# A change to a kernel

A Trainium2 kernel in raw Bass. Each change is traced through the code before it is run; then its result is given, and at the end why.

## The inputs

From the reference program:

~~~python
kernel_name = 'mk_gps_d2_gnn_r8_3b41a7'
~~~

The reference program's inputs, by name, type and shape:

~~~text
x: float32 [1250, 512]
src: int32 [20000]
dst: int32 [20000]
L0_gnn_W_self: float32 [512, 512]
L0_gnn_W_neigh: float32 [512, 512]
L0_gnn_bias: float32 [512]
L0_gnn_gamma: float32 [512]
L0_gnn_beta: float32 [512]
L0_mix_W_v: float32 [512, 512]
L0_mix_W_theta: float32 [512, 512]
L0_ffn_Wq: float32 [512, 1024]
L0_ffn_bq: float32 [1024]
L0_ffn_keys: float32 [8, 2, 256, 64]
L0_ffn_w_down: float32 [65536, 512]
L0_ffn_w_up: float32 [65536, 512]
L1_gnn_W_qkv: float32 [1536, 512]
L1_gnn_b_qkv: float32 [1536]
L1_gnn_W_ff: float32 [512, 512]
L1_gnn_b_ff: float32 [512]
L1_mix_w_qkv: float32 [1536, 512]
L1_mix_w_out: float32 [512, 512]
L1_mix_b_out: float32 [512]
L1_ffn_gw1: float32 [512, 256]
L1_ffn_gb1: float32 [256]
L1_ffn_gw2: float32 [256, 8]
L1_ffn_gb2: float32 [8]
L1_ffn_we1: float32 [8, 512, 1024]
L1_ffn_be1: float32 [8, 1024]
L1_ffn_we2: float32 [8, 1024, 512]
L1_ffn_be2: float32 [8, 512]
~~~

## The kernel

This version passes the check below. Parts that the changes do not touch are left out, as marked.

~~~python
from contextlib import ExitStack
import concourse.bass as bass
from concourse import mybir
F32 = mybir.dt.float32
F32R = mybir.dt.float32r
BF16 = mybir.dt.bfloat16
F16 = mybir.dt.float16
I32 = mybir.dt.int32
U32 = mybir.dt.uint32
U16 = mybir.dt.uint16
ALU = mybir.AluOpType
ACT = mybir.ActivationFunctionType
AX = mybir.AxisListType.X
P = 128
N = 1250
NT = -(-N // P)
NP = NT * P
TAIL = N - (NT - 1) * P
D = 512
KC = D // P
E = 20000
EPAIR = 250
EC = EPAIR // 2
NG = E // EPAIR
HEADS = 8
NKEYS = 256
TOPK = 8
EXP = 8
HID = 1024
HC = HID // P
SPLIT = 4
EPS = 1e-5
NEG = -1e30
CHUNKS = [(0, 512), (512, 512), (1024, 256)]
class Core:
    def __init__(self, nc, ctx, ins, out):
        self.nc, self.ctx, self.ins, self.out = nc, ctx, ins, out
        self.x = ctx.enter_context(nc.sbuf_tensor("x_rows", [P, NT, D], F32))
        self.xnT = ctx.enter_context(nc.sbuf_tensor("xnT", [P, KC, NP], F32))
        self.ident = ctx.enter_context(nc.sbuf_tensor("ident", [P, P], F32))
        self.shares = nc.dram_tensor("edge_shares", (NT, P, NT, P), F32, kind="Internal").ap()
        self.qk_parts = nc.dram_tensor("qk_parts", (2 * HEADS, 2, D // HEADS, NP), F32, kind="Internal").ap()
# ... lines 43 to 50 stand in the diff
        self.live.append(self.nc.alloc_semaphore(name=name))
        return self.live[-1]
    def end_stage(self):
        self.nc.clear_and_free_semaphores(self.live)
        self.live, self.passed = [], None
        self.nc.all_engine_barrier()
class RowStats:
    def __init__(self, c, st, tag):
        sb = lambda n, s: st.enter_context(c.nc.sbuf_tensor(tag + n, s, F32))
        self.c, self.stats, self.mv, self.rstd = c, sb("stats", [P, NT, 6]), sb("mv", [P, NT, 2]), sb("rstd", [P, NT])
        self.root = sb("root", [P, NT])
        self.s_mv, self.s_root = c.sem(tag + "moments"), c.sem(tag + "root")
    def moments(self, dve, part):
# ... lines 64 to 71 left out
        dve.wait_ge(self.s_root, part + 1)
        dve.reciprocal(self.rstd[:, lo:hi], self.root[:, lo:hi])
        dve.drain()
    def roots(self, act):
        for part, (lo, hi) in enumerate(((0, SPLIT), (SPLIT, NT))):
            act.wait_ge(self.s_mv, part + 1)
# ... lines 78 to 81 left out
def wait_alone(c, eng, sem, value):
    eng.wait_ge(sem, value)
    if c.passed is None:
        c.stage += 1
        c.passed = c.sem(f"passed{c.stage}")
    eng.sem_inc(c.passed, 1)
def column(t):
    return bass.ds(t * P, P)
def stage_prepare(c, keep, ahead):
    nc, ins = c.nc, c.ins
    neigh, kv = keep
    ws, keys, bias, gamma = ahead
    with ExitStack() as st:
        sb = lambda n, s, d=F32: st.enter_context(nc.sbuf_tensor(n, s, d))
        ps = lambda n, s: st.enter_context(nc.psum_tensor(n, s, F32))
        wv, wth, wn = sb("wv", [P, KC, D]), sb("wth", [P, KC, D]), sb("wn", [P, KC, D])
        rows, beta = sb("rows", [P, 2, D]), sb("beta", [P, D])
# ... lines 99 to 104 left out
        shifted = sb("shifted", [EC, 2, 2 * NG])
# ... lines 106 to 109 left out
        node_i, node_id = sb("node_i", [P, NP], I32), sb("node_id", [P, NP], F16)
        zero = sb("zero", [P, D], BF16)
        hot_dst, hot_src = sb("hot_dst", [EC, 2, 4, P], BF16), sb("hot_src", [EC, 2, 4, NP], BF16)
        cnt16, share, shareT = sb("cnt16", [P, 2, NP], U16), sb("share", [P, NP]), sb("shareT", [P, NT, P])
        deg, rdeg = sb("deg", [P, 2]), sb("rdeg", [P, 2])
        psB, psT = ps("psB", [P, 6, D]), ps("psT", [P, 2, D])
# ... lines 116 to 119 left out
        s = {n: c.sem("p_" + n) for n in names}
        block = st.enter_context(nc.Block())
# ... lines 122 to 124 left out
        def _(sp):
            sp.dma_start(edge_i[:, 0, :], ins["src"].rearrange("(g e) -> g e", g=NG)).then_inc(s["edges_in"], 16)
            sp.dma_start(edge_i[:, 1, :], ins["dst"].rearrange("(g e) -> g e", g=NG)).then_inc(s["edges_in"], 16)
            for name, lo, hi in (("x0", 0, SPLIT), ("x", SPLIT, NT - 1)):
                sp.dma_start(c.x[:, lo:hi, :], ins["x"][lo * P:hi * P, :].rearrange("(t p) d -> p t d", p=P)).then_inc(s[name], 16)
            sp.wait_ge(s["tail"], 1)
            sp.dma_start(c.x[0:TAIL, NT - 1, :], ins["x"][(NT - 1) * P:N, :]).then_inc(s["x"], 16)
            for w, name in ((wv, "W_vT"), (wth, "W_thetaT"), (wn, "W_neighT")):
                sp.dma_start(w[:, :, :], ins[name].rearrange("(k p) n -> p k n", p=P)).then_inc(s["w"], 16)
            sp.dma_start(beta[:, :], ins["beta"].partition_broadcast(P)).then_inc(s["w"], 16)
            sp.dma_start(ws[:, :, :], ins["W_selfT"].rearrange("(k p) n -> p k n", p=P)).then_inc(s["ahead"], 16)
            for dst, name in ((bias, "bias"), (gamma, "gamma")):
                sp.dma_start(dst[:, :], ins[name].partition_broadcast(P)).then_inc(s["ahead"], 16)
            for i in range(2):
                sp.dma_start(keys[64 * i:64 * i + 64, :, :], ins["keysT"][i]).then_inc(s["ahead"], 16)
            with sp.Fori(0, NT // 2) as j:
                for b in range(2):
                    t = j * 2 + b
                    sp.wait_ge(s["cnt_out"], j * 2 + (b + 1))
                    sp.dma_start(c.counts[bass.ds(t, 1), :, :].rearrange("a p n -> p (a n)"), cnt16[:, b, :]).then_inc(s[f"stored{b}"], 16)
                    wait_alone(c, sp, s["turned_out"], j * 6 + (3 * b + 3))
                    sp.dma_start(c.shares[bass.ds(t, 1), :, :, :].rearrange("u p a n -> p (u a) n"), shareT[:, :, :]).then_inc(s["kept"], 16)
            for b in range(2):
                sp.wait_ge(s[f"stored{b}"], 8 * NT)
            sp.wait_ge(s["kept"], 16 * NT)
            sp.wait_ge(s["ahead"], 80)
        @block.gpsimd
        def _(pool):
            pool.memset(c.x[96:P, NT - 1, :], 0.0).then_inc(s["tail"], 1)
            pool.wait_ge(s["tail"], 1)
            pool.memset(c.ident[:, :], 0.0).then_inc(s["id0"], 1)
            pool.wait_ge(s["id0"], 1)
            pool.affine_select(out=c.ident[:, :], in_=c.ident[:, :], compare_op=ALU.not_equal, fill=1.0,
                               base=0, pattern=[[-1, P]], channel_multiplier=1).then_inc(s["id"], 1)
            pool.memset(ones[:, :], 1.0).then_inc(s["ones"], 1)
            pool.memset(zero[:, :], 0.0).then_inc(s["zero"], 1)
            pool.iota(group_i[:, :], pattern=[[1, NG]], base=0, channel_multiplier=0).then_inc(s["const"], 1)
            pool.iota(tile_i[:, :], pattern=[[P, NT]], base=0, channel_multiplier=0).then_inc(s["const"], 1)
            pool.iota(node_i[:, :], pattern=[[1, NP]], base=0, channel_multiplier=0).then_inc(s["const"], 1)
            pool.wait_ge(s["const"], 3)
            pool.tensor_copy(group_id[:, :], group_i[:, :]).then_inc(s["const"], 1)
            pool.tensor_copy(tile_lo[:, :], tile_i[:, :]).then_inc(s["const"], 1)
            pool.tensor_copy(node_id[:, :], node_i[:, :]).then_inc(s["const"], 1)
        @block.vector
        def _(dve):
# ... lines 170 to 233 left out
            def one_hots(t, b):
                first = dve.value_load(bounds[0:1, bass.ds(t, 1)], min_val=0, max_val=NG - 1)
                many = dve.value_load(bounds[0:1, bass.ds(t + NT, 1)], min_val=1, max_val=NG // 2)
                before = dve.snap(done[b])
# ... lines 238 to 240 left out
                with dve.Fori(0, many) as i:
                    for j in range(4):
                        at = bass.ds(first + i * 2 + j // 2, 1)
# ... lines 244 to 262 left out
        def _(act):
# ... lines 264 to 279 left out
            def turned(t):
# ... lines 281 to 313 left out
        def _(pe):
# ... lines 315 to 372 left out
            def count(t, b):
                many = pe.value_load(bounds[0:1, bass.ds(t + NT, 1)], min_val=1, max_val=NG // 2)
                before = pe.snap(done[b])
# ... lines 376 to 413 left out
RING = 16
STEPS = HEADS // 2
PRODUCTS = 2 * KC + NT
def stage_layer0(c, keep, ahead):
    nc, ins = c.nc, c.ins
    neigh, kv = keep
    ws, keys, bias, gamma = ahead
    with ExitStack() as st:
        sb = lambda n, s, d=F32: st.enter_context(nc.sbuf_tensor("m_" + n, s, d))
        ps = lambda n, s: st.enter_context(nc.psum_tensor("m_" + n, s, F32))
        ring = sb("ring", [P, RING, 2 * D])
        wq, bq = sb("wq", [P, KC, HEADS * P]), sb("bq", [P, HEADS])
        share, h_sum = sb("share", [P, NT, P]), sb("h_sum", [P, D])
# ... lines 427 to 432 left out
        top, top_at = sb("top", [P, 2, 2, TOPK]), sb("top_at", [P, 2, 2, TOPK], U32)
# ... lines 434 to 438 left out
        lowest, expo, total = sb("lowest", [P, HEADS]), sb("expo", [P, HEADS, TOPK]), sb("total", [P, HEADS])
        inner, part, rtotal = sb("inner", [P, 2, TOPK]), sb("part", [P, 2, TOPK]), sb("rtotal", [P, 2])
# ... lines 441 to 445 left out
        block = st.enter_context(nc.Block())
        last_pair = NT * STEPS - 1
        @block.sync
        def _(sp):
            sp.dma_start(share[:, :, :], c.shares[0].rearrange("p a n -> p a n")).then_inc(s["share_in"], 16)
            sp.dma_start(wq[:, :, :], ins["Wq"].rearrange("(k p) n -> p k n", p=P)).then_inc(s["w"], 16)
            sp.dma_start(bq[:, :], ins["bqT"]).then_inc(s["w"], 16)
            for t in range(1, NT):
                sp.wait_ge(s["layer"], t)
                sp.dma_start(share[:, :, :], c.shares[t].rearrange("p a n -> p a n")).then_inc(s["share_in"], 16)
        @block.gpsimd
        def _(pool):
            pool.iota(number_i[:, :], pattern=[[1, TOPK]], base=0, channel_multiplier=0).then_inc(s["number0"], 1)
            pool.wait_ge(s["number0"], 1)
            pool.tensor_copy(number[:, :], number_i[:, :]).then_inc(s["number"], 1)
            for t in range(NT):
                for h in range(HEADS):
                    if h % 2 == 0:
                        pool.wait_ge(s["found"], t * STEPS + h // 2 + 1)
                    for k in range(TOPK):
                        nth = (t * HEADS + h) * TOPK + k
                        slot = nth % RING
                        if nth >= RING:
                            pool.wait_ge(s["slot_free"], nth - RING + 1)
                        pool.indirect_dma_start(ring[:, slot, :], None, ins["table"],
                                                bass.IndirectOffsetOnAxis(rows_at[:, h, k:k + 1], 0)).then_inc(s_land[slot], 16)
# ... lines 472 to 515 left out
        def use(dve, t, h):
            b = h % 2
            for k in range(TOPK):
                nth = (t * HEADS + h) * TOPK + k
                slot = nth % RING
# ... lines 521 to 720 left out
        sb = lambda n, s: st.enter_context(c.nc.sbuf_tensor(n, s, F32))
        keep = sb("neigh", [P, NT, D]), sb("kv", [P, KC, D])
        ahead = sb("ws", [P, KC, D]), sb("keys", [P, HEADS, NKEYS]), sb("bias", [P, D]), sb("gamma", [P, D])
# ... lines 724 to 727 left out
PAIRS = HEADS // 2
def chunked(w):
    return w.rearrange("(k p) n -> p k n", p=P)
def transposed_norm(c, tag, ahead):
    nc = c.nc
    with ExitStack() as st:
        norm = RowStats(c, st, tag)
        rows = st.enter_context(nc.sbuf_tensor(tag + "rows", [P, 2, D], F32))
        psT = st.enter_context(nc.psum_tensor(tag + "psT", [P, 2, D], F32))
        s_rows, s_tr, s_out, s_ahead = (c.sem(tag + n) for n in ("rows_ready", "turned", "stored", "ahead"))
        block = st.enter_context(nc.Block())
        @block.sync
        def _(sp):
            for dst, src in ahead:
                sp.dma_start(dst, src).then_inc(s_ahead, 16)
            sp.wait_ge(s_ahead, 16 * len(ahead))
        @block.vector
        def _(dve):
            norm.moments(dve, 0)
            for b in range(2):
                norm.normalise(dve, b, rows[:, b, :]).then_inc(s_rows, 1)
            norm.moments(dve, 1)
            with dve.Fori(1, NT // 2) as j:
                for b in range(2):
                    dve.wait_ge(s_tr, j * 2 + b)
                    norm.normalise(dve, j * 2 + b, rows[:, b, :]).then_inc(s_rows, 1)
        @block.tensor
        def _(pe):
            pe.sem_inc(s_tr, 1)
            pe.sem_inc(s_out, 1)
            with pe.Fori(0, NT // 2) as j:
                for b in range(2):
                    pe.wait_ge(s_rows, j * 2 + (b + 1))
                    pe.wait_ge(s_out, j * 2 + b)
                    for k in range(KC):
                        mm = pe.transpose(psT[:, b, k * P:(k + 1) * P], rows[:, b, k * P:(k + 1) * P], c.ident[:, :])
                    mm.then_inc(s_tr, 1)
        @block.scalar
        def _(act):
            norm.roots(act)
            with act.Fori(0, NT // 2) as j:
                for b in range(2):
                    wait_alone(c, act, s_tr, j * 2 + (b + 2))
                    act.activation(c.xnT[:, :, column(j * 2 + b)], psT[:, b, :].rearrange("p (k n) -> p k n", k=KC),
                                   ACT.Copy).then_inc(s_out, 1)
def stage_token_mix(c, mix, weights, ahead):
    nc, ins = c.nc, c.ins
    with ExitStack() as st:
        sb = lambda n, s, d=F32: st.enter_context(nc.sbuf_tensor("t_" + n, s, d))
        ps = lambda n, s: st.enter_context(nc.psum_tensor("t_" + n, s, F32))
# ... lines 778 to 788 left out
        block = st.enter_context(nc.Block())
        @block.sync
        def _(sp):
            for dst, src in ahead:
                sp.dma_start(dst, src).then_inc(s["ahead"], 16)
            sp.wait_ge(s["ahead"], 16 * len(ahead))
        @block.gpsimd
        def _(pool):
            pool.memset(kq[:, :, :], 0.0).then_inc(s["kq0"], 1)
            pool.memset(kT[:, :, N:NP], 0.0).then_inc(s["pad"], 1)
# ... lines 799 to 914 left out
def stage_projections(c, v, w, mix):
    nc, ins = c.nc, c.ins
    with ExitStack() as st:
        sb = lambda n, s, d=F32: st.enter_context(nc.sbuf_tensor("p3_" + n, s, d))
        ps = lambda n, s: st.enter_context(nc.psum_tensor("p3_" + n, s, F32))
# ... lines 920 to 926 left out
        block = st.enter_context(nc.Block())
# ... lines 928 to 954 left out
        def _(pool):
            pool.memset(tiny[:, :], 1e-30).then_inc(s["tiny"], 1)
# ... lines 957 to 980 left out
        def _(act):
# ... lines 982 to 988 left out
            for i in range(2 * PAIRS):
# ... lines 990 to 992 left out
                bias, scale = (bq8[:, i:i + 1], 64 ** -0.5) if i < PAIRS else (bqk[:, i:i + 1], 1.0)
                act.activation(full[:, i % 2, :], psP[:, i % 2, :, :].rearrange("p a n -> p (a n)")[:, 0:NP], ACT.Identity,
                               bias=bias, scale=scale).then_inc(s["full"], 1)
# ... lines 996 to 999 left out
        def _(dve):
# ... lines 1001 to 1019 left out
            for t in range(NT):
# ... lines 1021 to 1023 left out
                rows = v_row[:, t % 2, :].rearrange("p (h d) -> p h d", h=HEADS)
# ... lines 1025 to 1032 left out
def stage_edge_attention(c, v, msg, ahead):
    nc = c.nc
    with ExitStack() as st:
        sb = lambda n, s, d=F32: st.enter_context(nc.sbuf_tensor("a_" + n, s, d))
        ps = lambda n, s: st.enter_context(nc.psum_tensor("a_" + n, s, F32))
# ... lines 1038 to 1041 left out
        both, fold = sb("both", [P, 2, P]), sb("fold", [P, 64])
# ... lines 1043 to 1046 left out
        block = st.enter_context(nc.Block())
        def unit(n):
            at, i = n // 4, n % 4
# ... lines 1050 to 1072 left out
        def _(pool):
            pool.memset(prob[:, :, N:NP], 0.0).then_inc(s["pad"], 1)
            for n in range(UNITS):
                m, t, h = unit(n)
                if n >= 4:
                    pool.wait_ge(s["score"], n - 3)
                pool.dma_start(q[:, n % 4, :].bitcast(F32),
                               c.qk_parts[2 * m + h, :, :, :].rearrange("a p n -> (a p) n")[:, t * P:(t + 1) * P]).then_inc(s[f"q{n % 4}"], 16)
# ... lines 1081 to 1220 left out
def stage_join(c, msg, weights, ahead):
    nc = c.nc
    with ExitStack() as st:
        sb = lambda n, s, d=F32: st.enter_context(nc.sbuf_tensor("j_" + n, s, d))
        ps = lambda n, s: st.enter_context(nc.psum_tensor("j_" + n, s, F32))
        wff, bff, bout = weights
        mT, y, rows = sb("mT", [P, 2, KC, P]), sb("y", [P, 2, D]), sb("rows", [P, 2, D])
        stats, mv, var, root, rstd = sb("stats", [P, NT, 6]), sb("mv", [P, NT, 2]), sb("var", [P, NT]), sb("root", [P, NT]), sb("rstd", [P, NT])
        psT, psO, psN = ps("psT", [P, 2, D]), ps("psO", [P, 2, D]), ps("psN", [P, 2, D])
        s = {n: c.sem("j_" + n) for n in ("turned", "mT", "out", "sum_out", "var", "root", "rows", "norm_turned", "norm_out",
                                          "saved0", "saved1", "ahead")}
        block = st.enter_context(nc.Block())
        @block.sync
        def _(sp):
            for dst, src in ahead:
                sp.dma_start(dst, src).then_inc(s["ahead"], 16)
            for t in range(NT):
                sp.wait_ge(s["rows"], t + 1)
                sp.dma_start(c.norm_rows[t * P:(t + 1) * P, :], rows[:, t % 2, :]).then_inc(s[f"saved{t % 2}"], 16)
            for b in range(2):
                sp.wait_ge(s[f"saved{b}"], 16 * (NT // 2))
            sp.wait_ge(s["ahead"], 16 * len(ahead))
        @block.scalar
        def _(act):
            for t in range(NT + 2):
                if t < NT:
                    act.wait_ge(s["turned"], t + 1)
                    if t >= 2:
                        act.wait_ge(s["out"], t - 1)
                    act.activation(mT[:, t % 2, :, :], psT[:, t % 2, :].rearrange("p (k n) -> p k n", k=KC), ACT.Copy).then_inc(s["mT"], 1)
                if 1 <= t <= NT:
                    act.wait_ge(s["var"], t)
                    act.activation(root[:, t - 1:t], var[:, t - 1:t], ACT.Sqrt).then_inc(s["root"], 1)
                if t >= 2:
                    act.wait_ge(s["norm_turned"], t - 1)
                    act.activation(c.xnT[:, :, (t - 2) * P:(t - 1) * P], psN[:, t % 2, :].rearrange("p (k n) -> p k n", k=KC),
                                   ACT.Copy).then_inc(s["norm_out"], 1)
        @block.tensor
        def _(pe):
            def turn(t):
# ... lines 1261 to 1264 left out
                mm.then_inc(s["turned"], 1)
            turn(0)
            for t in range(NT + 2):
# ... lines 1268 to 1276 left out
                if t >= 2:
                    pe.wait_ge(s["rows"], t - 1)
# ... lines 1279 to 1284 left out
        def _(dve):
            dve.tensor_tensor(bff[:, :], bff[:, :], bout[:, :], ALU.add)
            dve.drain()
            for t in range(NT + 1):
# ... lines 1289 to 1299 left out
                if t >= 1:
# ... lines 1301 to 1307 left out
                    dve.tensor_scalar(rows[:, u % 2, :], c.x[:, u, :], mv[:, u, 0:1], rstd[:, u:u + 1],
                                      ALU.subtract, ALU.mult).then_inc(s["rows"], 1)
def stage_attention(c, ahead):
    ins = c.ins
    with ExitStack() as st:
        sb = lambda n, s: st.enter_context(c.nc.sbuf_tensor(n, s, F32))
# ... lines 1314 to 1327 left out
            c.end_stage()
        msg, join = sb("msg", [P, PAIRS * NT, P]), (sb("wff", [P, KC, D]), sb("bff", [P, D]), sb("bout", [P, D]))
        stage_edge_attention(c, heads, msg, [(join[0][:, :, :], chunked(ins["W_ffT"])), (join[1][:, :], ins["b_ff"].partition_broadcast(P)),
                                             (join[2][:, :], ins["b_out"].partition_broadcast(P))])
        c.end_stage()
        stage_join(c, msg, join, ahead)
        c.end_stage()
CHOICES = 2
BLOCKS = (CHOICES * N + EXP * (P - 1)) // P
FEWEST = -(-CHOICES * N // P)
def rows_of(t):
# ... lines 1339 to 1407 stand in the diff
                for i, (a, n) in enumerate(CHUNKS):
                    u = 3 * m + i
                    if u >= 2:
                        pe.wait_ge(s["relu"], u - 1)
                    for k in range(KC):
                        mm = pe.matmul(psG[:, u % 2, 0:n], gw1[:, k, m * P:(m + 1) * P], c.xnT[:, k, a:a + n],
                                       start=k == 0, stop=k == KC - 1)
                    mm.then_inc(s["hidden"], 1)
            pe.wait_ge(s["relu"], 6)
            for t in range(NT):
                for m in range(2):
                    mm = pe.matmul(psL[:, 0, t, :], gT[:, m, t * P:(t + 1) * P], gw2[:, m, :], start=m == 0, stop=m == 1)
            mm.then_inc(s["logits"], 1)
            pe.wait_ge(s["tri"], 1)
# ... lines 1422 to 1436 stand in the diff
                for i, (a, n) in enumerate(CHUNKS):
                    u = 3 * m + i
                    act.wait_ge(s["hidden"], u + 1)
                    act.activation(gT[:, m, a:a + n], psG[:, u % 2, 0:n], ACT.Relu, bias=gb1[:, m:m + 1]).then_inc(s["relu"], 1)
            act.wait_ge(s["shifted"], 1)
# ... lines 1442 to 1450 stand in the diff
            dve.tensor_tensor(logit[:, :, :], psL[:, 0, :, :], gb2[:, :].unsqueeze(1).to_broadcast([P, NT, EXP]), ALU.add)
            dve.drain()
            dve.tensor_reduce(peak[:, :], logit[:, :, :], AX, ALU.max)
            dve.drain()
            dve.tensor_tensor(logit[:, :, :], logit[:, :, :], wide(peak[:, :]), ALU.subtract).then_inc(s["shifted"], 1)
            dve.wait_ge(s["exp"], 1)
            dve.tensor_reduce(total[:, :], expo[:, :, :], AX, ALU.add)
            dve.drain()
            dve.reciprocal(peak[:, :], total[:, :])
            dve.drain()
            dve.tensor_tensor(gate[:, :, :], expo[:, :, :], wide(peak[:, :]), ALU.mult)
            dve.drain()
# ... lines 1463 to 1494 stand in the diff
                dve.drain()
            dve.tensor_scalar(filled_f[:, :], before[:, NT, :], float(P - 1), None, ALU.add)
            dve.drain()
            dve.tensor_copy(filled[:, :], filled_f[:, :])
            dve.drain()
            dve.tensor_scalar(filled[:, :], filled[:, :], 7, None, ALU.arith_shift_right)
            dve.drain()
            dve.tensor_copy(blocks[:, :], filled[:, :])
# ... lines 1503 to 1513 stand in the diff
            dve.tensor_tensor(rank[:, :, :], rank[:, :, :], base[:, :].unsqueeze(1).to_broadcast([P, NT, EXP]), ALU.add)
            dve.drain()
# ... lines 1516 to 1539 stand in the diff
            return eng.value_load(block_count[0:1, bass.ds(e, 1)], min_val=1, max_val=BLOCKS)
        def total_of(eng):
            return eng.value_load(first_block[0:1, EXP:EXP + 1], min_val=FEWEST, max_val=BLOCKS)
        @block.sync
        def _(sp):
            def load(e, b):
# ... lines 1546 to 1569 stand in the diff
            with pool.Fori(0, total - 1) as n:
# ... lines 1571 to 1578 stand in the diff
                pe.wait_ge(s["rows"], n * 16 + 16)
                for k in range(KC):
                    mm = pe.transpose(psT[:, k * P:(k + 1) * P], rows[:, k * P:(k + 1) * P], c.ident[:, :])
                mm.then_inc(s["turned"], 1)
            turn(0)
            with pe.Fori(0, EXP // 2) as i:
                for b in range(2):
                    first, many = first_of(pe, i * 2 + b), count_of(pe, i * 2 + b)
                    wait_alone(c, pe, s[f"w{b}"], i * 32 + 32)
                    with pe.Fori(0, many) as j:
                        n = first + j
                        pe.wait_ge(s["rowsT"], n + 1)
                        pe.wait_ge(s["gelu"], n * HC)
                        for m in range(HC):
                            for k in range(KC):
                                mm = pe.matmul(psU[:, m, :], w1[:, b, k, m * P:(m + 1) * P], rowsT[:, k, :],
                                               start=k == 0, stop=k == KC - 1)
# ... lines 1596 to 1602 stand in the diff
                            mm = pe.matmul(psY[:, :], hT[:, m, :], w2[:, b, m, :], start=m == 0, stop=m == HC - 1)
                        mm.then_inc(s["down"], 1)
        @block.scalar
        def _(act):
            with act.Fori(0, EXP) as e:
                first, many = first_of(act, e), count_of(act, e)
                with act.Fori(0, many) as j:
                    n = first + j
                    wait_alone(c, act, s["down"], n)
                    for m in range(HC):
                        if m % (HC // 2) == 0:
                            wait_alone(c, act, s["hidden" if m else "up"], n + 1)
                        act.activation(hT[:, m, :], psU[:, m, :], ACT.Gelu,
# ... lines 1616 to 1688 stand in the diff
        c = Core(nc, ctx, ins, out)
        layer0(c)
        gate, loads = gate_weights(c, ctx)
        stage_attention(c, loads)
        stage_experts(c, gate)
def host_layout(a):
    import numpy as np
    def cc(v):
        return np.ascontiguousarray(v)
    def T(v):
# ... lines 1699 to 1715 left out
def kernel(**inputs):
# ... lines 1717 to 1720 left out
    ins = {name: nc.dram_tensor("in_" + name, a.shape, mybir.dt.from_np(a.dtype), kind="ExternalInput").ap()
# ... lines 1722 to 1725 left out
~~~

## The check

Each version is built for the chip and then run in the instruction-level simulator with its race detector on. The run must end, and the outputs must be finite and agree with the reference within bounds. A version can fail by a data race, a semaphore race, a deadlock, NaN or inf, wrong values, a read of memory that it has not written, or a refusal by the build. The simulator fills memory that was never written with NaN and refuses most reads of bytes that still belong to an earlier tile. The race detector takes semaphore waits and drains, with what follows from them, as order. Queue order serves between TensorE's matmuls and transposes, except in the row-tile case below; on another engine it does not order a compute instruction's write after an earlier compute instruction's read, whatever the distance. It also counts as data races, when nothing orders them, two engines on one PSUM bank and 32-partition quadrant, reads included; two matmuls from different row tiles of one tiling mode into one bank and quadrant; and two Pool instructions in which different Q7 cores both read or both write the same 16 partitions, the cores being counted from each operand's start partition. A wait on an engine's compute instruction covers its earlier compute instructions. Most reads of SBUF or PSUM bytes last written under another tensor's name are refused, padding included.

## Change 1, to the kernel above

~~~diff
--- before.py
+++ after.py
@@ -43,8 +43,7 @@
         self.log_counts = nc.dram_tensor("edge_log_counts", (NT, P, NP), F32, kind="Internal").ap()
         self.counts = nc.dram_tensor("edge_counts", (NT, P, NP), U16, kind="Internal").ap()
         self.norm_rows = nc.dram_tensor("norm_rows", (NP, D), F32, kind="Internal").ap()
-        self.slot_list = nc.dram_tensor("slot_list", (BLOCKS * P, 1), U32, kind="Internal").ap()
-        self.slot_rows = nc.dram_tensor("slot_rows", (BLOCKS * P, D), F32, kind="Internal").ap()
+        self.sum_rows = nc.dram_tensor("sum_rows", (NP + BLOCKS * P, D), F32, kind="Internal").ap()
         self.live = []
         self.stage, self.passed = 0, None
     def sem(self, name):
@@ -1339,69 +1338,61 @@
     return P if t < NT - 1 else TAIL
 def stage_gate(c, route, weights, ahead):
     nc, ins = c.nc, c.ins
-    share, slot_of, slots, first_block, block_count = route
+    gather_at, scatter_at, slot_share, first_block, block_count = route
     with ExitStack() as st:
         sb = lambda n, s, d=F32: st.enter_context(nc.sbuf_tensor("r_" + n, s, d))
         ps = lambda n, s: st.enter_context(nc.psum_tensor("r_" + n, s, F32))
-        gw1, gw2, gb1, gb2, be2 = weights
+        gw1, gw2, gb1, gb2 = weights
         gT = sb("gT", [P, 2, NP])
         logit, expo, gate = sb("logit", [P, NT, EXP]), sb("expo", [P, NT, EXP]), sb("gate", [P, NT, EXP])
         peak, total, top, top_at = sb("peak", [P, NT]), sb("total", [P, NT]), sb("top", [P, NT, 8]), sb("top_at", [P, NT, 8], U32)
         at, expert_i, expert = sb("at", [P, NT, 8]), sb("expert_i", [P, EXP], I32), sb("expert", [P, EXP])
         gap, second, first, hit = sb("gap", [P, NT]), sb("second", [P, NT]), sb("first", [P, NT]), sb("hit", [P, 2, NT, EXP])
-        part, comb = sb("part", [P, 2, NT, EXP]), sb("comb", [P, NT, EXP])
+        share, part = sb("share", [P, CHOICES, NT]), sb("part", [P, 2, NT, EXP])
         member, below, ones = sb("member", [P, NT, EXP]), sb("below", [P, P]), sb("ones", [P, P])
         rank, tally, before = sb("rank", [P, NT, EXP]), sb("tally", [P, NT, EXP]), sb("before", [P, NT + 1, EXP])
         filled_f, filled, blocks = sb("filled_f", [P, EXP]), sb("filled", [P, EXP], I32), sb("blocks", [P, EXP])
         start, base = sb("start", [P, EXP + 1]), sb("base", [P, EXP])
-        slot_f = sb("slot_f", [P, 2, NT])
-        blank = sb("blank", [P, D])
-        row_id, spare = sb("row_id", [P, NT], U32), sb("spare", [P, BLOCKS], U32)
-        combT = sb("combT", [EXP, NT, P])
-        psG, psL, psC, psB = ps("psG", [P, 2, D]), ps("psL", [P, 3, NT, EXP]), ps("psC", [EXP, 3, D]), ps("psB", [P, 2, D])
-        s = {n: c.sem("r_" + n) for n in ("iota", "expert", "hidden", "relu", "logits", "shifted", "exp", "gap", "exp2", "comb",
-                                          "turned", "combT", "bias", "x", "tri", "both", "member", "ranked", "slot", "list0",
-                                          "listed", "slots", "blank", "blanked", "ahead")}
+        slot_f, slot_of = sb("slot_f", [P, CHOICES * NT]), sb("slot_of", [P, CHOICES * NT], U32)
+        slot_row, slot_block = sb("slot_row", [P, CHOICES * NT], U32), sb("slot_block", [P, CHOICES * NT], U32)
+        place_i, place = sb("place_i", [P, P], I32), sb("place", [P, P])
+        node_i, node = sb("node_i", [P, NT], I32), sb("node", [P, NT])
+        spare_i, spare = sb("spare_i", [P, BLOCKS + 1], I32), sb("spare", [P, BLOCKS + 1])
+        row_hot, block_hot = sb("row_hot", [P, CHOICES * NT, P]), sb("block_hot", [P, CHOICES * NT, BLOCKS + 1])
+        value = sb("value", [P, 2, CHOICES * NT, BLOCKS + 1])
+        found, empty = sb("found", [P, BLOCKS + 1]), sb("empty", [P, BLOCKS + 1])
+        psG, psL, psN = ps("psG", [P, 2, D]), ps("psL", [P, 3, NT, EXP]), ps("psN", [P, 2, BLOCKS + 1])
+        s = {n: c.sem("r_" + n) for n in ("iota", "floats", "hidden", "relu", "logits", "shifted", "exp", "gap", "exp2", "tri", "both",
+                                          "member", "ranked", "rows", "values", "slots", "kept", "ahead")}
         block = st.enter_context(nc.Block())
         def wide(ap):
             return ap.unsqueeze(2).to_broadcast([P, NT, EXP])
         @block.sync
         def _(sp):
-            sp.wait_ge(s["iota"], 7)
-            sp.dma_start(c.slot_list.rearrange("(p b) a -> p (b a)", p=P), spare[:, :]).then_inc(s["list0"], 16)
-            sp.wait_ge(s["blank"], 1)
             for dst, src in ahead:
                 sp.dma_start(dst, src).then_inc(s["ahead"], 16)
-            for i in range(FEWEST, BLOCKS):
-                sp.dma_start(c.slot_rows[i * P:(i + 1) * P, :], blank[:, :]).then_inc(s["blanked"], 16)
-            sp.wait_ge(s["blanked"], 16 * (BLOCKS - FEWEST))
-            sp.wait_ge(s["listed"], 16 * CHOICES * NT)
-            sp.dma_start(slots[:, 0:BLOCKS], c.slot_list.rearrange("(b p) a -> p (b a)", p=P), allow_slow_non_contiguous=True).then_inc(s["slots"], 16)
-            sp.wait_ge(s["slots"], 16)
+            for t in range(NT):
+                sp.dma_start(c.sum_rows[t * P:(t + 1) * P, :], c.x[:, t, :]).then_inc(s["kept"], 16)
+            sp.wait_ge(s["kept"], 16 * NT)
             sp.wait_ge(s["ahead"], 16 * len(ahead))
         @block.gpsimd
         def _(pool):
             pool.iota(expert_i[:, :], pattern=[[1, EXP]], base=0, channel_multiplier=0).then_inc(s["iota"], 1)
-            pool.iota(row_id[:, :], pattern=[[P, NT]], base=0, channel_multiplier=1).then_inc(s["iota"], 1)
-            pool.iota(spare[:, :], pattern=[[0, BLOCKS]], base=NP - 1, channel_multiplier=0).then_inc(s["iota"], 1)
+            pool.iota(place_i[:, :], pattern=[[1, P]], base=0, channel_multiplier=0).then_inc(s["iota"], 1)
+            pool.iota(node_i[:, :], pattern=[[P, NT]], base=1 - NP, channel_multiplier=1).then_inc(s["iota"], 1)
+            pool.iota(spare_i[:, :], pattern=[[P, BLOCKS + 1]], base=1, channel_multiplier=1).then_inc(s["iota"], 1)
             pool.memset(below[:, :], 1.0).then_inc(s["iota"], 1)
             pool.memset(ones[:, :], 1.0).then_inc(s["iota"], 1)
-            pool.memset(blank[:, :], 0.0).then_inc(s["blank"], 1)
-            pool.wait_ge(s["iota"], 5)
-            pool.tensor_copy(expert[:, :], expert_i[:, :]).then_inc(s["iota"], 1)
-            pool.tensor_copy(slots[:, BLOCKS:BLOCKS + 1], spare[:, 0:1]).then_inc(s["iota"], 1)
+            pool.wait_ge(s["iota"], 6)
+            pool.tensor_copy(expert[:, :], expert_i[:, :]).then_inc(s["floats"], 1)
+            pool.tensor_copy(place[:, :], place_i[:, :]).then_inc(s["floats"], 1)
+            pool.tensor_copy(node[:, :], node_i[:, :]).then_inc(s["floats"], 1)
+            pool.tensor_copy(spare[:, :], spare_i[:, :]).then_inc(s["floats"], 1)
             pool.affine_select(out=below[:, :], in_=below[:, :], compare_op=ALU.is_gt, fill=0.0, base=0,
                                pattern=[[1, P]], channel_multiplier=-1).then_inc(s["tri"], 1)
             pool.wait_ge(s["both"], 1)
             pool.affine_select(out=member[:, NT - 1, :], in_=member[:, NT - 1, :], compare_op=ALU.is_ge, fill=0.0,
                                base=TAIL - 1, pattern=[[0, EXP]], channel_multiplier=-1).then_inc(s["member"], 1)
-            pool.wait_ge(s["slot"], 1)
-            pool.wait_ge(s["list0"], 16)
-            for i in range(CHOICES):
-                for t in range(NT):
-                    r = rows_of(t)
-                    pool.indirect_dma_start(c.slot_list, bass.IndirectOffsetOnAxis(slot_of[0:r, i, t:t + 1], 0),
-                                            row_id[0:r, t:t + 1], None).then_inc(s["listed"], 16)
         @block.tensor
         def _(pe):
             for m in range(2):
@@ -1422,15 +1413,13 @@
             pe.wait_ge(s["member"], 1)
             pe.matmul(psL[:, 1, :, :], below[:, :], member[:, :, :], start=True, stop=True)
             pe.matmul(psL[:, 2, :, :], ones[:, :], member[:, :, :], start=True, stop=True).then_inc(s["ranked"], 1)
-            pe.wait_ge(s["comb"], 1)
-            for t in range(NT):
-                mm = pe.transpose(psC[:, t // 4, t % 4 * P:(t % 4 + 1) * P], comb[:, t, :], c.ident[:, :])
-            mm.then_inc(s["turned"], 1)
-            pe.wait_ge(s["combT"], 1)
-            for t in range(NT):
-                if t >= 2:
-                    pe.wait_ge(s["x"], t - 1)
-                pe.matmul(psB[:, t % 2, :], combT[:, t, :], be2[:, :], start=True, stop=True).then_inc(s["bias"], 1)
+            pe.wait_ge(s["values"], 1)
+            for i in range(CHOICES):
+                pe.wait_ge(s["rows"], i + 1)
+                for t in range(NT):
+                    u, r = i * NT + t, rows_of(t)
+                    mm = pe.matmul(psN[:, :, :], row_hot[0:r, u, :], value[0:r, :, u, :], start=u == 0, stop=u == CHOICES * NT - 1)
+            mm.then_inc(s["slots"], 1)
         @block.scalar
         def _(act):
             for m in range(2):
@@ -1442,9 +1431,6 @@
             act.activation(expo[:, :, :], logit[:, :, :], ACT.Exp).then_inc(s["exp"], 1)
             act.wait_ge(s["gap"], 1)
             act.activation(second[:, :], gap[:, :], ACT.Exp).then_inc(s["exp2"], 1)
-            act.wait_ge(s["turned"], 1)
-            act.activation(combT[:, :, :], psC[:, :, :].rearrange("p a (b n) -> p (a b) n", n=P)[:, 0:NT, :],
-                           ACT.Copy).then_inc(s["combT"], 1)
         @block.vector
         def _(dve):
             dve.wait_ge(s["logits"], 1)
@@ -1463,32 +1449,28 @@
             for t in range(NT):
                 dve.max(top[:, t, :], gate[:, t, :])
             dve.drain()
+            dve.tensor_tensor(gap[:, :], top[:, :, 1], top[:, :, 0], ALU.subtract).then_inc(s["gap"], 1)
             for t in range(NT):
                 dve.max_index(top_at[:, t, :], top[:, t, :], gate[:, t, :])
-            dve.tensor_tensor(gap[:, :], top[:, :, 1], top[:, :, 0], ALU.subtract).then_inc(s["gap"], 1)
             dve.drain()
             dve.tensor_copy(at[:, :, :], top_at[:, :, :])
-            dve.wait_ge(s["exp2"], 1)
-            dve.tensor_scalar(first[:, :], second[:, :], 1.0, None, ALU.add)
-            dve.drain()
-            dve.reciprocal(gap[:, :], first[:, :])
-            dve.drain()
-            dve.tensor_tensor(share[:, 1, :], second[:, :], gap[:, :], ALU.mult)
-            dve.tensor_copy(share[:, 0, :], gap[:, :])
-            dve.wait_ge(s["iota"], 7)
+            dve.wait_ge(s["floats"], 4)
+            dve.drain()
             ids = expert[:, :].unsqueeze(1).to_broadcast([P, NT, EXP])
             for i in range(CHOICES):
                 dve.tensor_tensor(hit[:, i, :, :], wide(at[:, :, i]), ids, ALU.is_equal)
             dve.drain()
             dve.tensor_tensor(member[:, :, :], hit[:, 0, :, :], hit[:, 1, :, :], ALU.add).then_inc(s["both"], 1)
-            for i in range(CHOICES):
-                dve.tensor_tensor(part[:, i, :, :], hit[:, i, :, :], wide(share[:, i, :]), ALU.mult)
-            dve.drain()
-            dve.tensor_tensor(comb[:, :, :], part[:, 0, :, :], part[:, 1, :, :], ALU.add).then_inc(s["comb"], 1)
+            dve.wait_ge(s["exp2"], 1)
+            dve.tensor_scalar(first[:, :], second[:, :], 1.0, None, ALU.add)
+            dve.drain()
+            dve.reciprocal(share[:, 0, :], first[:, :])
+            dve.drain()
+            dve.tensor_tensor(share[:, 1, :], second[:, :], share[:, 0, :], ALU.mult)
+            dve.memset(before[:, 0, :], 0.0)
+            dve.memset(start[:, 0:1], 0.0)
             dve.wait_ge(s["ranked"], 1)
             dve.tensor_copy(tally[:, :, :], psL[:, 2, :, :])
-            dve.memset(before[:, 0, :], 0.0)
-            dve.memset(start[:, 0:1], 0.0)
             dve.drain()
             for t in range(NT):
                 dve.tensor_tensor(before[:, t + 1, :], before[:, t, :], tally[:, t, :], ALU.add)
@@ -1503,11 +1485,9 @@
             dve.drain()
             dve.tensor_scalar(blocks[:, :], blocks[:, :], 1.0, None, ALU.max)
             dve.drain()
-            dve.tensor_copy(block_count[:, :], blocks[:, :])
             for e in range(EXP):
                 dve.tensor_tensor(start[:, e + 1:e + 2], start[:, e:e + 1], blocks[:, e:e + 1], ALU.add)
                 dve.drain()
-            dve.tensor_copy(first_block[:, :], start[:, :])
             dve.tensor_scalar(base[:, :], start[:, 0:EXP], float(P), None, ALU.mult)
             dve.tensor_tensor(rank[:, :, :], psL[:, 1, :, :], before[:, 0:NT, :], ALU.add)
             dve.drain()
@@ -1516,24 +1496,50 @@
             for i in range(CHOICES):
                 dve.tensor_tensor(part[:, i, :, :], hit[:, i, :, :], rank[:, :, :], ALU.mult)
             dve.drain()
-            dve.tensor_reduce(slot_f[:, :, :], part[:, :, :, :], AX, ALU.add)
-            dve.drain()
-            dve.tensor_copy(slot_of[:, :, :], slot_f[:, :, :]).then_inc(s["slot"], 1)
-            for t in range(NT):
-                dve.wait_ge(s["bias"], t + 1)
-                dve.tensor_tensor(c.x[:, t, :], c.x[:, t, :], psB[:, t % 2, :], ALU.add).then_inc(s["x"], 1)
+            dve.tensor_reduce(slot_f[:, :], part[:, :, :, :].rearrange("p i t e -> p (i t) e"), AX, ALU.add)
+            dve.drain()
+            dve.tensor_copy(slot_of[:, :], slot_f[:, :])
+            dve.drain()
+            dve.tensor_scalar(slot_row[:, :], slot_of[:, :], P - 1, None, ALU.bitwise_and)
+            dve.tensor_scalar(slot_block[:, :], slot_of[:, :], 7, None, ALU.logical_shift_right)
+            dve.drain()
+            wide_b = [P, CHOICES * NT, BLOCKS + 1]
+            dve.tensor_tensor(block_hot[:, :, :], slot_block[:, :].unsqueeze(2).to_broadcast(wide_b),
+                              place[:, 0:BLOCKS + 1].unsqueeze(1).to_broadcast(wide_b), ALU.is_equal)
+            dve.drain()
+            for i in range(CHOICES):
+                own = slice(i * NT, (i + 1) * NT)
+                dve.tensor_tensor(value[:, 0, own, :], block_hot[:, own, :], node[:, :].unsqueeze(2).to_broadcast([P, NT, BLOCKS + 1]), ALU.mult)
+            dve.tensor_tensor(value[:, 1, :, :], block_hot[:, :, :],
+                              share[:, :, :].rearrange("p i t -> p (i t)").unsqueeze(2).to_broadcast(wide_b), ALU.mult).then_inc(s["values"], 1)
+            for i in range(CHOICES):
+                own = slice(i * NT, (i + 1) * NT)
+                dve.tensor_tensor(row_hot[:, own, :], slot_row[:, own].unsqueeze(2).to_broadcast([P, NT, P]),
+                                  place[:, :].unsqueeze(1).to_broadcast([P, NT, P]), ALU.is_equal).then_inc(s["rows"], 1)
+            dve.tensor_copy(block_count[:, :], blocks[:, :])
+            dve.tensor_copy(first_block[:, :], start[:, :])
+            dve.wait_ge(s["slots"], 1)
+            dve.tensor_scalar(found[:, :], psN[:, 0, :], float(NP - 1), None, ALU.add)
+            dve.tensor_copy(slot_share[:, 0:BLOCKS + 1], psN[:, 1, :])
+            dve.drain()
+            dve.tensor_copy(gather_at[:, :], found[:, :])
+            dve.scalar_tensor_tensor(out=empty[:, :], in0=found[:, :], scalar=float(NP - 1), in1=spare[:, :], op0=ALU.is_equal, op1=ALU.mult)
+            dve.drain()
+            dve.tensor_tensor(scatter_at[:, :], found[:, :], empty[:, :], ALU.add)
 def stage_expert_layers(c, route, weights):
     nc, ins = c.nc, c.ins
-    share, slot_of, slots, first_block, block_count = route
+    gather_at, scatter_at, slot_share, first_block, block_count = route
     with ExitStack() as st:
         sb = lambda n, s, d=F32: st.enter_context(nc.sbuf_tensor("e_" + n, s, d))
         ps = lambda n, s: st.enter_context(nc.psum_tensor("e_" + n, s, F32))
-        w1, w2, be1 = weights
-        at, rows, rowsT = sb("at", [P, 1], U32), sb("rows", [P, D]), sb("rowsT", [P, KC, P])
-        hT, y = sb("hT", [P, HC, P]), sb("y", [P, D])
+        w1, w2, be1, be2 = weights
+        at, out_at, rows, rowsT = sb("at", [P, 1], U32), sb("out_at", [P, 1], U32), sb("rows", [P, D]), sb("rowsT", [P, KC, P])
+        hT, sum_y, y = sb("hT", [P, HC, P]), sb("sum", [P, D]), sb("y", [P, D])
         psT, psU, psY = ps("psT", [P, D]), ps("psU", [P, HC, P]), ps("psY", [P, D])
-        s = {n: c.sem("e_" + n) for n in ("w0", "w1", "at", "rows", "turned", "rowsT", "up", "hidden", "gelu", "down", "y", "stored")}
+        s = {n: c.sem("e_" + n) for n in ("w0", "w1", "be2", "at", "rows", "turned", "rowsT", "up", "hidden", "gelu", "down", "taken",
+                                          "y", "out_at", "stored", "all", "out")}
         block = st.enter_context(nc.Block())
+        PARTS = 10
         def first_of(eng, e):
             return eng.value_load(first_block[0:1, bass.ds(e, 1)], min_val=0, max_val=BLOCKS)
         def count_of(eng, e):
@@ -1546,24 +1552,34 @@
                 sp.dma_start(w1[:, b, :, :], ins["we1"][bass.ds(e, 1), :, :].rearrange("e (k p) n -> p (e k) n", p=P)).then_inc(s[f"w{b}"], 16)
                 sp.dma_start(w2[:, b, :, :], ins["we2"][bass.ds(e, 1), :, :].rearrange("e (k p) n -> p (e k) n", p=P)).then_inc(s[f"w{b}"], 16)
             sp.sem_inc(s["w0"], 32)
+            for e in range(EXP):
+                sp.dma_start(be2[:, e, :], ins["be2"][e].partition_broadcast(P)).then_inc(s["be2"], 16)
             load(1, 1)
             with sp.Fori(1, EXP // 2) as i:
                 for b in range(2):
                     done = first_of(sp, i * 2 + (b - 1))
                     wait_alone(c, sp, s["down"], done)
                     load(i * 2 + b, b)
+            sp.wait_ge(s["all"], 1)
+            for i in range(PARTS):
+                rows_i = slice(i * (N // PARTS), (i + 1) * (N // PARTS))
+                sp.dma_start(c.out[rows_i, :], c.sum_rows[rows_i, :]).then_inc(s["out"], 16)
+            sp.wait_ge(s["out"], 16 * PARTS)
         @block.gpsimd
         def _(pool):
             total = total_of(pool)
             def fetch(n):
                 wait_alone(c, pool, s["turned"], n)
-                pool.tensor_copy(at[:, :], slots[:, bass.ds(n, 1)]).then_inc(s["at"], 1)
+                pool.tensor_copy(at[:, :], gather_at[:, bass.ds(n, 1)]).then_inc(s["at"], 1)
                 wait_alone(c, pool, s["at"], n + 1)
                 pool.indirect_dma_start(rows[:, :], None, c.norm_rows, bass.IndirectOffsetOnAxis(at[:, 0:1], 0)).then_inc(s["rows"], 16)
             def store(n):
+                pool.tensor_copy(out_at[:, :], scatter_at[:, bass.ds(n, 1)]).then_inc(s["out_at"], 1)
+                wait_alone(c, pool, s["out_at"], n + 1)
                 wait_alone(c, pool, s["y"], n + 1)
-                pool.dma_start(c.slot_rows[bass.ds(n * P, P), :], y[:, :]).then_inc(s["stored"], 16)
-            pool.tensor_copy(at[:, :], slots[:, 0:1]).then_inc(s["at"], 1)
+                pool.indirect_dma_start(c.sum_rows, bass.IndirectOffsetOnAxis(out_at[:, 0:1], 0), y[:, :], None,
+                                        compute_op=ALU.add).then_inc(s["stored"], 16)
+            pool.tensor_copy(at[:, :], gather_at[:, 0:1]).then_inc(s["at"], 1)
             pool.wait_ge(s["at"], 1)
             pool.indirect_dma_start(rows[:, :], None, c.norm_rows, bass.IndirectOffsetOnAxis(at[:, 0:1], 0)).then_inc(s["rows"], 16)
             fetch(1)
@@ -1571,8 +1587,9 @@
                 fetch(n + 2)
                 store(n)
             store(total - 1)
+            wait_alone(c, pool, s["rows"], total * 16 + 16)
             wait_alone(c, pool, s["stored"], total * 16)
-            wait_alone(c, pool, s["rows"], total * 16 + 16)
+            pool.sem_inc(s["all"], 1)
         @block.tensor
         def _(pe):
             def turn(n):
@@ -1596,7 +1613,7 @@
                             if m % (HC // 2) == HC // 2 - 1:
                                 mm.then_inc(s["up" if m < HC // 2 else "hidden"], 1)
                         turn(n + 1)
-                        pe.wait_ge(s["y"], n)
+                        pe.wait_ge(s["taken"], n)
                         for m in range(HC):
                             if m % (HC // 4) == 0:
                                 pe.wait_ge(s["gelu"], n * HC + (m + HC // 4))
@@ -1616,73 +1633,43 @@
                                        bias=be1[:, bass.ds(e * HC + m, 1)]).then_inc(s["gelu"], 1)
         @block.vector
         def _(dve):
-            total = total_of(dve)
             def keep_turned(n):
                 dve.wait_ge(s["turned"], n + 1)
                 dve.tensor_copy(rowsT[:, :, :], psT[:, :].rearrange("p (k n) -> p k n", k=KC)).then_inc(s["rowsT"], 1)
-            def keep_output(n):
+            def keep_output(n, e):
                 dve.wait_ge(s["down"], n + 1)
+                dve.tensor_tensor(sum_y[:, :], psY[:, :], be2[:, bass.ds(e, 1), :].rearrange("p e d -> p (e d)"), ALU.add).then_inc(s["taken"], 1)
+                dve.drain()
                 dve.wait_ge(s["stored"], n * 16)
-                dve.tensor_copy(y[:, :], psY[:, :]).then_inc(s["y"], 1)
+                dve.tensor_scalar(y[:, :], sum_y[:, :], slot_share[:, bass.ds(n, 1)], None, ALU.mult).then_inc(s["y"], 1)
             keep_turned(0)
-            with dve.Fori(0, total) as n:
-                dve.wait_ge(s["hidden"], n + 1)
-                keep_turned(n + 1)
-                keep_output(n)
-def stage_combine(c, route):
-    nc = c.nc
-    share, slot_of, slots, first_block, block_count = route
-    depth = 8
-    with ExitStack() as st:
-        got = st.enter_context(nc.sbuf_tensor("c_got", [P, depth, D], F32))
-        s_got = [c.sem(f"c_got{i}") for i in range(depth)]
-        s_used, s_out = c.sem("c_used"), c.sem("c_out")
-        block = st.enter_context(nc.Block())
-        @block.gpsimd
-        def _(pool):
-            for t in range(NT):
-                for i in range(CHOICES):
-                    n, r = t * CHOICES + i, rows_of(t)
-                    if n >= depth:
-                        pool.wait_ge(s_used, n - depth + 1)
-                    pool.indirect_dma_start(got[0:r, n % depth, :], None, c.slot_rows,
-                                            bass.IndirectOffsetOnAxis(slot_of[0:r, i, t:t + 1], 0)).then_inc(s_got[n % depth], 16)
-        @block.vector
-        def _(dve):
-            for t in range(NT):
-                for i in range(CHOICES):
-                    n, r = t * CHOICES + i, rows_of(t)
-                    dve.wait_ge(s_got[n % depth], 16 * (n // depth + 1))
-                    dve.drain()
-                    dve.scalar_tensor_tensor(out=c.x[0:r, t, :], in0=got[0:r, n % depth, :], scalar=share[0:r, i, t:t + 1],
-                                             in1=c.x[0:r, t, :], op0=ALU.mult, op1=ALU.add).then_inc(s_used, 1)
-        @block.sync
-        def _(sp):
-            for t in range(NT):
-                r = rows_of(t)
-                sp.wait_ge(s_used, CHOICES * (t + 1))
-                sp.dma_start(c.out[t * P:t * P + r, :], c.x[0:r, t, :]).then_inc(s_out, 16)
-            sp.wait_ge(s_out, 16 * NT)
+            dve.wait_ge(s["be2"], 16 * EXP)
+            with dve.Fori(0, EXP) as e:
+                first, many = first_of(dve, e), count_of(dve, e)
+                with dve.Fori(0, many) as j:
+                    n = first + j
+                    dve.wait_ge(s["hidden"], n + 1)
+                    keep_turned(n + 1)
+                    keep_output(n, e)
 def gate_weights(c, st):
     ins = c.ins
     sb = lambda n, s: st.enter_context(c.nc.sbuf_tensor("x_" + n, s, F32))
-    gate = sb("gw1", [P, KC, 2 * P]), sb("gw2", [P, 2, EXP]), sb("gb1", [P, 2]), sb("gb2", [P, EXP]), sb("be2", [EXP, D])
-    gw1, gw2, gb1, gb2, be2 = gate
+    gate = sb("gw1", [P, KC, 2 * P]), sb("gw2", [P, 2, EXP]), sb("gb1", [P, 2]), sb("gb2", [P, EXP])
+    gw1, gw2, gb1, gb2 = gate
     return gate, [(gw1[:, :, :], chunked(ins["gw1"])), (gw2[:, :, :], chunked(ins["gw2"])), (gb1[:, :], ins["gb1T"]),
-                  (gb2[:, :], ins["gb2"].partition_broadcast(P)), (be2[:, :], ins["be2"])]
+                  (gb2[:, :], ins["gb2"].partition_broadcast(P))]
 def stage_experts(c, gate):
     ins = c.ins
     with ExitStack() as st:
         sb = lambda n, s, d: st.enter_context(c.nc.sbuf_tensor("x_" + n, s, d))
-        route = (sb("share", [P, CHOICES, NT], F32), sb("slot_of", [P, CHOICES, NT], U32), sb("slots", [P, BLOCKS + 1], U32),
+        route = (sb("gather_at", [P, BLOCKS + 1], U32), sb("scatter_at", [P, BLOCKS + 1], U32), sb("slot_share", [P, 2 * BLOCKS], F32),
                  sb("first_block", [P, EXP + 1], I32), sb("block_count", [P, EXP], I32))
-        layers = sb("w1", [P, 2, KC, HID], F32), sb("w2", [P, 2, HC, D], F32), sb("be1", [P, EXP * HC], F32)
+        layers = (sb("w1", [P, 2, KC, HID], F32), sb("w2", [P, 2, HC, D], F32), sb("be1", [P, EXP * HC], F32),
+                  sb("be2", [P, EXP, D], F32))
         stage_gate(c, route, gate, [(layers[0][:, 0, :, :], chunked(ins["we1"][0])), (layers[1][:, 0, :, :], chunked(ins["we2"][0])),
                                     (layers[2][:, :], ins["be1T"])])
         c.end_stage()
         stage_expert_layers(c, route, layers)
-        c.end_stage()
-        stage_combine(c, route)
         c.end_stage()
 def build(nc, ins, out):
     with ExitStack() as ctx:
~~~

### Trace

1. Hunks in order.
- Core: `slot_list` and `slot_rows` go; DRAM `sum_rows` of shape (NP + BLOCKS*P, D) comes.
- stage_gate head: new route tuple, one-hot tiles, `psN` [P, 2, BLOCKS+1], new semaphores.
- Gate sync and pool: `c.x` is copied into `sum_rows` (`kept`); new iotas; `floats`; the scatter to `slot_list` goes.
- Gate PE: 20 matmuls into `psN`, waits on `values` and `rows`, increment of `slots`.
- Gate ACT: the `combT` copy goes.
- Gate DVE: `gap` moves earlier, `share` is reordered, memsets move, one-hots, `gather_at`, `scatter_at`, `slot_share`.
- Expert stage: `be2` loads, `out_at`, accumulating scatter into `sum_rows`, `sum_y`, `taken`, final copy to `c.out`.
- `stage_combine` goes; `be2` becomes [P, EXP, D].

2. Constants. NT = 10, NP = 1280, TAIL = 98, BLOCKS = (2500 + 1016)//128 = 27, FEWEST = 20. `sum_rows` has 1280 + 3456 = 4736 rows.

3. Who writes `sum_rows` before the accumulate? The gate stage writes rows 0..1279 from `c.x[:, t, :]`, and `sp.wait_ge(s["kept"], 16 * NT)` closes that before the stage barrier. Rows 1280..4735 have no writer anywhere: the old `blank` memset and the `blanked` DMAs are removed, and nothing takes their place.

4. Values of `scatter_at`. `node` = t*128 + p + 1 − 1280. For a filled slot (row q, block b), `psN[q, 0, b]` holds that node value, and `found` adds 1279, giving t*128 + p. For an empty slot `psN` is 0 and `found` = 1279. `spare[q, b]` = 1 + 128b + q, and `empty` = (found == 1279) * spare. So an empty slot gets `scatter_at` = 1280 + 128b + q. For b = 0, q = 0 that is 1280. For b = 26, q = 127 it is 4735, the last row, in bounds. Column 27 would be out of bounds, but `store(n)` runs only to n = total − 1 ≤ 26.

5. Do empty slots occur among stored blocks? There are 2500 filled slots, and 2500 = 19*128 + 68, so it is not a multiple of 128. At least 20 blocks (2560 slots) are stored, so at least 60 slots are empty on any input. `store` scatters all 128 partitions of `y[:, :]` with `compute_op=ALU.add`. The Trainium skill, "DMA: Bandwidth & Descriptors", states that an accumulating DMA reads its destination and writes it later. Each empty slot therefore reads a `sum_rows` row at or above 1280 that was never written. The simulator holds NaN there, and NaN + 0 stays NaN in that row. Those rows do not reach `c.out`, which copies rows 0..1249 in ten parts of 125. The read of unwritten bytes itself is certain.

6. Gate pool. Six increments of `iota` (four iotas, two memsets) match `wait_ge(s["iota"], 6)`. The four copies raise `floats` to 4, and DVE waits for 4 before it reads `expert`, `place`, `node` and `spare`. All pool operands start at partition 0, so each core keeps to its own 16 partitions.

7. Gate DVE, first part.
- `gap` reads `top` after the drain. `max_index` only reads `top` and writes `top_at`, then a drain follows.
- `at` is written, then `wait floats`, then a drain, then `hit`.
- `gap` is no longer overwritten.
- `share[:, 0]` is written, drained, then read. `share[:, 1]` is drained by the drain after `tally`.
- `before[:, 0]` and `start[:, 0:1]` are covered by that same drain.

8. PSUM banks. `psG` is 2 banks; `psL` is 960 B and `psN` is 224 B per partition. Could DVE read `psL` while PE writes `psN` in a shared bank? PE starts `psN` after `values` ≥ 1, which DVE raises after the `rank` read of `psL[:, 1]` and several drains, so the two are ordered. DVE reads `psN` only after `slots`.

9. The `psN` group. `start=u == 0` writes all 128 partitions × 56 columns, and later matmuls add. K is 128, or 98 for t = 9; both start at partition 0. `values` is raised by the last `value` write, and a wait on it covers the earlier ones. `rows` reaches 1 and then 2, matching i + 1. `row_hot[0:98]` leaves out the pad rows. U32 inputs to `is_equal` are converted to fp32 and are small. The bitwise ops have U32 in and out.

10. Gate tail.
- `found` is drained before its readers.
- `empty` is drained before the add into U32 `scatter_at`; values stay below 2^24.
- `slot_share[:, 0:28]` is written, and reads use n ≤ 26.
- The removed `slot`, `bias`, `x`, `comb` waits go with their producers.

11. Expert pool. Order of issue: initial fetch, `fetch(1)`, then `fetch(n+2)` and `store(n)` for n = 0..total−2, then `store(total−1)`.
- Does `store(1)` overwrite `out_at` while the scatter of `store(0)` still reads it? Before that copy, pool runs `fetch(3)`, which waits `turned` ≥ 3, that is `turn(2)`.
- PE issues `turn(2)` in trip n = 1, after `rows` ≥ 48, `rowsT` ≥ 2, `gelu` ≥ 8 and `taken` ≥ 0.
- `rowsT` = 2 comes from `keep_turned(1)`, before `keep_output(0)`. None of these follow from `stored` ≥ 16.
- For n = 2, `turn(3)` follows `rowsT` ≥ 3, from `keep_turned(2)`, which precedes `keep_output(1)` and its `stored` ≥ 16 wait. That only concerns the copy of `store(2)`, which needs `stored` ≥ 32 and is not given it.
- So the `out_at` copy in `store(n)` has no wait on `stored` ≥ 16n. The scatter DMA of `store(n−1)` reads `out_at` as its offset operand, and queue order on Pool does not order this copy's write after that read. By contrast, `at` is closed through `turned` ≥ n, which follows `rows` ≥ 16n. This is an unordered write after read on `out_at`, first at `store(1)`.

12. Consecutive accumulates. `store(n)` waits `y` ≥ n+1, which follows DVE's `stored` ≥ 16n, so they are ordered. Indices within one DMA are unique.

13. `psY` and `sum_y`. PE waits `taken` ≥ n before overwriting `psY`. The rewrite of `sum_y` in trip n+1 follows `down` ≥ n+2. That chain runs through `gelu` and `hidden` to `rowsT` ≥ n+2 and `taken` ≥ n+1, both raised before the `y` instruction of trip n, which reads `sum_y`. No drain lies between that read and the next write. `turned` ≥ n+3 needs `rows` from `fetch(n+2)`, issued before `store(n)`, so it adds no order. This is a second unordered write after read, at trip 1.

14. Ranking. The read of unwritten rows occurs in the first block with an empty slot, which is expert 0's last block. With about 312 tokens per expert that is near n = 2. The NaN stays out of the output, and whether the simulator refuses that DRAM read is not settled by the printed lines. The `out_at` race falls at `store(1)` and the `sum_y` race at DVE trip 1. Both come earlier and hold on every schedule for the detector. The forecast is a data race, with the unwritten read next in line.

Verdict before the run: it fails with a data race (chance of passing: 4 in 100).

### Result

The version failed with a data race.

~~~text
RaceCondition: Single-core race (core 0)
WRITE(e_out_at) without proper synchronization with prior op READ(e_out_at) that updates e_stored to 16, but this WRITE only waited on e_stored >= 0 since its last clear or decrement (420 increments before that are not counted).
Prior Instruction I-18215 :  PL DMACopy out=[dt.float32@sum_rows_set:[[512, 4736], [1, 512]]] in=[dt.float32@e_y_set:[[512, 128], [1, 512]], dt.uint32@e_out_at_set:[[1, 128], [1, 1]], R[Pool_last_index_18213]] queue=qPoolDynamic mode=Copy oob_is_err=True cce_op=AluOpType.add single_packet=False ant_dge_precooked=False  update:S[e_stored]+=16
Current Instruction I-18202 :  PL TensorCopy out=[dt.uint32@e_out_at_set:[[1, 128], [1, 1]]] in=[dt.uint32@x_scatter_at_set:R[Pool_tmp_18205][[28, 128], [1, 1]]]  update:S[e_out_at]++1
~~~

## Trying a fix

Step 11 names this fault: copy I-18202 in `store(1)` rewrites `e_out_at` under `e_stored >= 0`, while scatter I-18215 raises it to 16. `store(n)` must wait for 16n. Steps 5 and 13 are mended too: unwritten `sum_rows` rows and `sum_y`.

~~~diff
--- before.py
+++ after.py
@@ -1362,7 +1362,8 @@
         value = sb("value", [P, 2, CHOICES * NT, BLOCKS + 1])
         found, empty = sb("found", [P, BLOCKS + 1]), sb("empty", [P, BLOCKS + 1])
+        blank = sb("blank", [P, D])
         psG, psL, psN = ps("psG", [P, 2, D]), ps("psL", [P, 3, NT, EXP]), ps("psN", [P, 2, BLOCKS + 1])
         s = {n: c.sem("r_" + n) for n in ("iota", "floats", "hidden", "relu", "logits", "shifted", "exp", "gap", "exp2", "tri", "both",
-                                          "member", "ranked", "rows", "values", "slots", "kept", "ahead")}
+                                          "member", "ranked", "rows", "values", "slots", "kept", "ahead", "blank", "blanked")}
         block = st.enter_context(nc.Block())
         def wide(ap):
@@ -1374,4 +1375,8 @@
             for t in range(NT):
                 sp.dma_start(c.sum_rows[t * P:(t + 1) * P, :], c.x[:, t, :]).then_inc(s["kept"], 16)
+            sp.wait_ge(s["blank"], 1)
+            for i in range(BLOCKS):
+                sp.dma_start(c.sum_rows[NP + i * P:NP + (i + 1) * P, :], blank[:, :]).then_inc(s["blanked"], 16)
+            sp.wait_ge(s["blanked"], 16 * BLOCKS)
             sp.wait_ge(s["kept"], 16 * NT)
             sp.wait_ge(s["ahead"], 16 * len(ahead))
@@ -1384,4 +1389,5 @@
             pool.memset(below[:, :], 1.0).then_inc(s["iota"], 1)
             pool.memset(ones[:, :], 1.0).then_inc(s["iota"], 1)
+            pool.memset(blank[:, :], 0.0).then_inc(s["blank"], 1)
             pool.wait_ge(s["iota"], 6)
             pool.tensor_copy(expert[:, :], expert_i[:, :]).then_inc(s["floats"], 1)
@@ -1575,4 +1581,5 @@
                 pool.indirect_dma_start(rows[:, :], None, c.norm_rows, bass.IndirectOffsetOnAxis(at[:, 0:1], 0)).then_inc(s["rows"], 16)
             def store(n):
+                wait_alone(c, pool, s["stored"], n * 16)
                 pool.tensor_copy(out_at[:, :], scatter_at[:, bass.ds(n, 1)]).then_inc(s["out_at"], 1)
                 wait_alone(c, pool, s["out_at"], n + 1)
@@ -1638,4 +1645,5 @@
                 dve.tensor_copy(rowsT[:, :, :], psT[:, :].rearrange("p (k n) -> p k n", k=KC)).then_inc(s["rowsT"], 1)
             def keep_output(n, e):
+                dve.drain()
                 dve.wait_ge(s["down"], n + 1)
                 dve.tensor_tensor(sum_y[:, :], psY[:, :], be2[:, bass.ds(e, 1), :].rearrange("p e d -> p (e d)"), ALU.add).then_inc(s["taken"], 1)
~~~

Before each `out_at` copy, n scatters have been issued, so `stored` can reach exactly 16n and no deadlock arises. The drain orders the `sum_y` read before its next write. Blanking covers rows 1280 to 4735; its 27 DMAs raise `blanked` to 432. `blank` takes 2 KiB per partition, as the removed tile of that name did. The remaining risk is a further fault in the expert stage or in the final copy, behind the first stop. Chance of passing: 80 in 100.

The patched version ran through, but was refused by a rule of the check.

~~~text
negative_wait: it waits on a semaphore against a negative constant, or a register that may be negative, for which a chip waits for ever: leave such a wait out: ['Pool_tmp_18256']
~~~

### A second try, on top of the first

The first fault is gone and the patched version ran through; the first try's patch fell short on a rule about waits. The message names only `Pool_tmp_18256`. The one Pool wait count with a subtraction left in it is likely its source: `store(total - 1)` makes the added wait's `n * 16` into 16·total − 16. At run time `total` is 20 to 27, so the value is 304 to 416, but the register is held as possibly negative. In the loop `n` starts at 0, and the other waits of `store` add 1, which cancels the subtraction. A repair needs the same order without that count. DVE waits for `stored` at 16n before the instruction that raises `y` to n + 1, so `y` waited for ahead of the `out_at` copy supplies it, and the added wait can go.

~~~diff
--- before.py
+++ after.py
@@ -1581,8 +1581,7 @@
                 pool.indirect_dma_start(rows[:, :], None, c.norm_rows, bass.IndirectOffsetOnAxis(at[:, 0:1], 0)).then_inc(s["rows"], 16)
             def store(n):
-                wait_alone(c, pool, s["stored"], n * 16)
+                wait_alone(c, pool, s["y"], n + 1)
                 pool.tensor_copy(out_at[:, :], scatter_at[:, bass.ds(n, 1)]).then_inc(s["out_at"], 1)
                 wait_alone(c, pool, s["out_at"], n + 1)
-                wait_alone(c, pool, s["y"], n + 1)
                 pool.indirect_dma_start(c.sum_rows, bass.IndirectOffsetOnAxis(out_at[:, 0:1], 0), y[:, :], None,
                                         compute_op=ALU.add).then_inc(s["stored"], 16)
~~~

The copy in `store(n)` now follows `y` ≥ n + 1, which follows `stored` ≥ 16n, so the previous scatter has finished reading `out_at`. The final call waits for `total`, a count that the version already used. Both waits stood before the same scatter, so swapping them adds no cycle. The run already went through with the blanked rows and the drain. What is left is that the named register belongs to another wait, or that the detector misses the indirect order. Chance of passing: 91 in 100.

The patched version passed the check.

The run confirms that the reordered waits and the added drain satisfy the check and that the negative count is gone; the patched version was not run on a chip. The patch cures the `out_at` fault. It gives up the overlap of the `out_at` copy with the wait for `y`, and adds 27 DMAs that the gate stage waits for. No run shows the blanking or the drain to be necessary.

## Why change 1 failed

Queue order on Pool does not order a compute instruction's write after the read of an earlier compute instruction or DMA; this rule is the check's. No wait before the `out_at` copy of `store(n)` carried `stored` ≥ 16n: `wait_alone(c, pool, s["y"], n + 1)`, which carries it, stood after the copy.

The same rule, on DVE, covers the rewrite of `sum_y`, which no run reported.

On a chip, harm depends on when the indirect DMA reads its offsets, which nothing shown settles.

The trace in hindsight. Step 11 decided it: its counts hold, and the first run stopped at the pair it names, in `store(1)`. The `sum_y` race of step 13 was mended together with it, so no run tested that race alone.

No run bears out the words of step 14 "with the unwritten read next in line". Those rows do not reach `c.out`. Its "near n = 2" and the claim that both races "come earlier" rest on a guess of about 312 tokens per expert: with fewer than 128 tokens for expert 0, block 0 itself has an empty slot. Nor is the first block with an empty slot always "expert 0's last block": if expert 0 has a nonzero multiple of 128 tokens, its blocks have none.

To carry over. When a compute instruction in a loop refills a single tile that a DMA reads, such as the offset tile of an indirect DMA, check that something orders the refill after the previous DMA that read it, as a wait that follows, directly or through a chain of waits, from that DMA's completion semaphore does; a wait placed between the refill and the new DMA comes too late.
